# A change to a kernel

A Trainium2 kernel in raw Bass. Each change is traced through the code before it is run; then its result is given, and at the end why.

## The inputs

From the reference program:

~~~python
kernel_name = 'mk_adj_resnorm_d1_adj_r2_4123bd'
_drawn_inputs = setup_inputs
def setup_inputs(seed: int=0):
    np.random.seed(seed)
    _w = jnp.asarray
    def _rec_inputs():
        import jax
        import jax.numpy as jnp
        _gk = jax.random.key(seed)
        x = 7.22e-05 + 1 * jax.random.normal(jax.random.fold_in(_gk, 1), (64, 128, 128), jnp.float32)
        _w = (1.0 + jnp.arange(128, dtype=jnp.float32)) ** (-0.5)
        _w = _w / _w.mean()
        _pij = jnp.clip(0.015625 * _w[:, None] * _w[None, :], 0.0, 1.0)
        _a = jax.random.uniform(jax.random.fold_in(_gk, 2), (64, 128, 128)) < _pij
        _af = _a.astype(jnp.float32)
        adj = _af
        _nm = jnp.ones((64, 128), dtype=bool)
        nodemask = jnp.where(_nm, 1.0, 0.0).astype(jnp.float32)
        return (x, adj, nodemask)
    x, adj, nodemask = _rec_inputs()
    def _L0_gnn_setup():
        import jax, jax.numpy as jnp
        import numpy as np
        B, N, D, C, L = (64, 256, 128, 128, 5)
        EDGE_P = 0.02
        def _gru_cell(m, h, w_ih, w_hh, b_ih, b_hh):
            gi = m @ w_ih.T + b_ih
            gh = h @ w_hh.T + b_hh
            i_r, i_z, i_n = jnp.split(gi, 3, axis=-1)
            h_r, h_z, h_n = jnp.split(gh, 3, axis=-1)
            r = jax.nn.sigmoid(i_r + h_r)
            z = jax.nn.sigmoid(i_z + h_z)
            n = jnp.tanh(i_n + r * h_n)
            return (1.0 - z) * n + z * h
        key = jax.random.key(seed)
        ks = jax.random.split(key, 8)
        x = jax.random.normal(ks[0], (B, N, D), dtype=jnp.float32)
        adj = (jax.random.uniform(ks[1], (B, N, N)) < EDGE_P).astype(jnp.float32)
        mask = jnp.ones((B, N), dtype=jnp.float32)
        s = 1.0 / np.sqrt(C).astype(np.float32)
        weight = jax.random.uniform(ks[2], (L, C, C), minval=-s, maxval=s, dtype=jnp.float32)
        w_ih = jax.random.uniform(ks[3], (3 * C, C), minval=-s, maxval=s, dtype=jnp.float32)
        w_hh = jax.random.uniform(ks[4], (3 * C, C), minval=-s, maxval=s, dtype=jnp.float32)
        b_ih = jax.random.uniform(ks[5], (3 * C,), minval=-s, maxval=s, dtype=jnp.float32)
        b_hh = jax.random.uniform(ks[6], (3 * C,), minval=-s, maxval=s, dtype=jnp.float32)
        return dict(x=x, adj=adj, mask=mask, weight=weight, w_ih=w_ih, w_hh=w_hh, b_ih=b_ih, b_hh=b_hh)
    _L0_gnn_all = _L0_gnn_setup()
    _L0_gnn_in = {k: v for k, v in _L0_gnn_all.items() if k in ('weight', 'w_ih', 'w_hh', 'b_ih', 'b_hh')}
    del _L0_gnn_all
    return {'x': x, 'adj': adj, 'nodemask': nodemask, 'L0_gnn_weight': _L0_gnn_in['weight'], 'L0_gnn_w_ih': _L0_gnn_in['w_ih'], 'L0_gnn_w_hh': _L0_gnn_in['w_hh'], 'L0_gnn_b_ih': _L0_gnn_in['b_ih'], 'L0_gnn_b_hh': _L0_gnn_in['b_hh']}
def setup_inputs(seed=0):
    import zlib
    import numpy as np
    out = dict(_drawn_inputs(seed))
    spreads = {}
    factors = {}
    for name, (base, spread) in spreads.items():
        noise = np.random.default_rng([zlib.crc32(name.encode()), seed]).standard_normal(out[name].shape)
        drawn = base * np.exp(spread * noise) if base else spread * noise
        out[name] = jnp.asarray(drawn.astype(out[name].dtype))
    for name, factor in factors.items():
        out[name] = (out[name] * factor).astype(out[name].dtype)
    return out
~~~

## The kernel

This version passes the check below.

~~~python
import concourse.bass as bass
from concourse import mybir
from contextlib import ExitStack
def step_order(tiles, layers, lanes):
    per_lane = tiles // lanes
    rows = per_lane * layers + 1
    cells = {}
    for lane in range(lanes):
        row = 0
        for turn in range(per_lane):
            for layer in range(layers):
                if row == layers + lane:
                    cells[row, lane] = ("over", lane)
                    row += 1
                cells[row, lane] = ((lane, turn), layer)
                row += 1
    order, number = [], {}
    for row in range(rows):
        for lane in range(lanes):
            name, layer = cells[row, lane]
            order.append((number.setdefault(name, len(number)), layer))
    return order
def gated_graph_layers(
    nc: bass.Bass,
    x: bass.AP,
    xT: bass.AP,
    adj: bass.AP,
    weightT: bass.AP,
    w_T: bass.AP,
    columns: bass.AP,
    out: bass.AP,
):
    fp32 = mybir.dt.float32
    fp16 = mybir.dt.float16
    i32 = mybir.dt.int32
    ALU = mybir.AluOpType
    ACT = mybir.ActivationFunctionType
    AX = mybir.AxisListType
    GRAPHS, N, C = x.shape
    LAYERS = weightT.shape[0]
    GATES = 3
    PER_TILE = 4
    W = PER_TILE * N
    TILES = GRAPHS // PER_TILE
    LANES = 5
    LN_EPS = 1e-5
    GR, GZ, GN = 0, 1, 2
    EXP_ONE = float(1 << 23)
    TOP = 14
    ORDER = step_order(TILES, LAYERS, LANES)
    STEPS = len(ORDER)
    END = STEPS
    TILE = [t for t, _ in ORDER]
    LAYER = [l for _, l in ORDER]
    FIRST = {t: s for s, (t, l) in enumerate(ORDER) if l == 0}
    FINAL = {t: s for s, (t, l) in enumerate(ORDER) if l == LAYERS - 1}
    RANKED = sorted(range(TILES), key=lambda t: FINAL[t])
    PART_BUFS = 8
    SPLIT = LANES - 2
    def buf(step):
        return TILE[step] % PART_BUFS
    BEFORE = [max((p for p in range(s) if TILE[p] == TILE[s]), default=None) for s in range(STEPS)]
    BUF_BEFORE = [max((p for p in range(s) if buf(p) == buf(s)), default=None) for s in range(STEPS)]
    BUF_USES = [sum(buf(p) == buf(s) for p in range(s + 1)) for s in range(STEPS)]
    def done(step):
        return step + 1
    BATCHES = [(0, 1), (1, 2), (2, 5), (5, 8), (8, 11), (11, 14), (14, 16)]
    BATCH_OF = [b for b, (t0, t1) in enumerate(BATCHES) for _ in range(t0, t1)]
    LARGEST = {8: 5, 9: 6, 10: 7, 11: 8, 14: 9, 15: 10, 27: 11, 28: 12, 29: 13, 31: 14, 32: 15}
    SPREAD = {11: 3, 16: 4, 34: 5, 39: 6}
    PEAKS = {12: 3, 17: 4, 36: 5, 41: 6}
    EXPS = {12: 3, 17: 4, 36: 5, 41: 6}
    SIGMAS = {13: 3, 18: 4, 37: 5, 42: 6}
    PRODUCTS = {15: 3, 20: 4, 39: 5, 44: 6}
    START = {17: 5, 18: 6, 19: 7, 21: 8, 22: 9, 23: 10, 40: 11, 41: 12, 45: 13, 46: 14, 50: 15}
    ADJACENCY = {0: 2, 1: 3, 2: 4, 13: 5, 14: 6, 15: 7, 16: 8, 18: 9, 19: 10, 31: 11, 32: 12, 33: 13, 34: 14, 37: 15}
    FOLD = {2: 2, 4: 3, 6: 4}
    FOLD_HIGH = {3: 2, 5: 3, 7: 4}
    FOLD_LOW = {4: 2, 6: 3, 8: 4}
    TURN = {26: 0, 31: 1, 36: 2, 41: 3, 46: 4, 51: 5, 53: 6, 55: 7, 57: 8, 59: 9, 61: 10}
    TURN_EARLY = {77: 11, 78: 12, 79: 13}
    UNSCALE = {27: (0, (0, 1)), 28: (0, (2, 3)), 32: (1, (0, 1)), 33: (1, (2, 3)), 37: (2, (0, 1)), 38: (2, (2, 3)),
               42: (3, (0, 1)), 43: (3, (2, 3)), 47: (4, (0, 1)), 48: (4, (2, 3))}
    for _rank, _slot in ((5, 52), (6, 54), (7, 56), (8, 58), (9, 60), (10, 62)):
        UNSCALE[_slot] = (_rank, (0, 1, 2, 3))
    UNSCALE_LATE = {77: 11, 78: 12, 79: 13}
    RESIDUAL = {29: 0, 34: 1, 39: 2, 44: 3, 49: 4, 53: 5, 55: 6, 57: 7, 59: 8, 61: 9, 63: 10, 78: 11, 79: 12, 80: 13}
    STATS = {30: 0, 35: 1, 40: 2, 45: 3, 50: 4, 54: 5, 56: 6, 58: 7, 60: 8, 62: 9, 64: 10}
    NORM_BATCHES = [(0, 5), (5, 8), (8, 11), (11, 14), (14, 16)]
    NORM_BATCH_OF = [b for b, (r0, r1) in enumerate(NORM_BATCHES) for _ in range(r0, r1)]
    CHAIN = {51: (0, 0), 52: (0, 4), 53: (0, 8), 54: (0, 12), 59: (1, 0), 61: (1, 4), 63: (1, 8), 65: (1, 12),
             66: (2, 0), 67: (2, 4), 68: (2, 8), 69: (2, 12)}
    CHAIN_STAGES = 14
    NORMALIZE = {}
    _counts = {55: 1, 56: 3, 57: 1, 58: 3, 59: 1, 60: 3, 61: 1, 62: 3, 63: 1, 64: 3,
               66: 3, 67: 3, 68: 3, 69: 3, 70: 3, 71: 3, 72: 3, 73: 3}
    _next = 0
    for _slot, _count in _counts.items():
        NORMALIZE[_slot] = range(_next, _next + _count)
        _next += _count
    TAIL_RANK = _next // PER_TILE
    STORE = {next(s for s, cols in NORMALIZE.items() if 4 * r + 3 in cols) + 1: r for r in range(TAIL_RANK)}
    TAIL_DVE = {11: (), 12: (), 13: (), 14: (0, 1), 15: (0, 1)}
    TAIL_ACT = {11: (0, 1), 12: (0, 1), 13: (0, 1), 14: (2,), 15: (2,)}
    TAIL_POOL = {11: (2, 3), 12: (2, 3), 13: (2, 3), 14: (3,), 15: (3,)}
    LOAD_X = {0: 5, 1: 6, 2: 7, 3: 8, 4: 9, 5: 10, 17: 11, 18: 12, 19: 13, 20: 14, 21: 15}
    LOAD_ADJ = {6: 5, 7: 6, 8: 7, 9: 8, 10: 9, 11: 10, 22: 11, 23: 12, 24: 13, 25: 14, 26: 15}
    LOAD_NODES = {12: 0, 13: 1, 14: 2, 15: 3, 16: 4, 27: 5, 28: 6, 29: 7, 30: 8, 31: 9, 32: 10,
                  33: 11, 34: 12, 35: 13, 36: 14, 37: 15}
    ADJ_BUFS = 6
    ctx = ExitStack()
    with ctx:
        def sb(name, shape, dt=fp32):
            return ctx.enter_context(nc.sbuf_tensor(name, shape, dt))
        def ps(name):
            return ctx.enter_context(nc.psum_tensor(name, [128, W], fp32))
        def sem(name):
            return ctx.enter_context(nc.semaphore(name))
        wT_sb = sb("wT_sb", [128, LAYERS, C])
        w_sb = sb("w_sb", [128, 2, GATES * C])
        wih_sb, whh_sb = w_sb[:, 0, :], w_sb[:, 1, :]
        BIH, BHH, MASKS = 0, GATES, 2 * GATES
        columns_sb = sb("columns_sb", [128, MASKS + GRAPHS])
        bias_rz = sb("bias_rz", [128, 2])
        whh_hi = sb("whh_hi", [128, GATES * C], fp16)
        whh_lo = sb("whh_lo", [128, GATES * C], fp16)
        u_hi = [sb(f"u_hi{l}", [128, GATES * C], fp16) for l in range(LAYERS)]
        u_lo = [sb(f"u_lo{l}", [128, GATES * C], fp16) for l in range(LAYERS)]
        ident = sb("ident", [128, 128])
        col_no = sb("col_no", [128, 32])
        row_no = sb("row_no", [128, 32])
        warm = sb("warm", [128, 1])
        w_peak = sb("w_peak", [128, 3])
        w_peaks = sb("w_peaks", [128, 3])
        w_bound = sb("w_bound", [128, 1])
        w_exp = sb("w_exp", [128, 1], i32)
        omega = sb("omega", [128, 1])
        omega_u = sb("omega_u", [128, 1])
        w_cols = sb("w_cols", [128, 2])
        hT = [sb(f"hT{t}", [128, W]) for t in range(TILES)]
        nodes = [sb(f"nodes{t}", [128, W]) for t in range(TILES)]
        adj_sb = [sb(f"adj_sb{i}", [128, W]) for i in range(ADJ_BUFS)]
        A = [sb(f"A{t}", [128, W], fp16) for t in range(TILES)]
        NEG, SIG, BHN, INV, OUT, MSK = 0, 1, 2, 3, 4, 5
        scale = sb("scale", [128, TILES, MSK + PER_TILE])
        peak = sb("peak", [128, TILES])
        peaks = sb("peaks", [128, TILES])
        exps = sb("exps", [128, TILES], i32)
        h_parts = [sb(f"h_parts{i}", [128, 2 * W], fp16) for i in range(PART_BUFS)]
        h_nodes = [sb(f"h_nodes{i}", [128, 2 * W], fp16) for i in range(PART_BUFS)]
        g_hi = [sb(f"g_hi{i}", [128, W], fp16) for i in range(2)]
        g_lo = [sb(f"g_lo{i}", [128, W], fp16) for i in range(2)]
        r_sb = [sb(f"r_sb{i}", [128, W]) for i in range(2)]
        z_sb = [sb(f"z_sb{i}", [128, W]) for i in range(2)]
        t_sb = [sb(f"t_sb{i}", [128, W]) for i in range(2)]
        e_sb = [sb(f"e_sb{i}", [128, W]) for i in range(2)]
        plain = [sb(f"plain{i}", [128, W]) for i in range(2)]
        COLS = TILES * PER_TILE
        stats = sb("stats", [128, COLS, 6])
        mean_sum = sb("mean_sum", [128, COLS])
        mean_gap = sb("mean_gap", [128, COLS])
        square_sum = sb("square_sum", [128, COLS])
        var_eps = sb("var_eps", [128, COLS])
        gap_square = sb("gap_square", [128, COLS])
        minus_half = sb("minus_half", [128, COLS])
        rstd = sb("rstd", [128, COLS])
        newton = sb("newton", [128, COLS])
        shift = sb("shift", [128, COLS])
        P_hn, P_r, P_z, P_T = ps("P_hn"), ps("P_r"), ps("P_z"), ps("P_T")
        P_in = [ps("P_in0"), ps("P_in1")]
        P_agg = [ps("P_agg0"), ps("P_agg1")]
        s_w, s_weight, s_columns = sem("s_w"), sem("s_weight"), sem("s_columns")
        s_x = [sem(f"s_x{t}") for t in range(TILES)]
        s_adj = [sem(f"s_adj{t}") for t in range(TILES)]
        s_nodes = [sem(f"s_nodes{t}") for t in range(TILES)]
        s_node = [sem(f"s_node{i}") for i in range(PART_BUFS)]
        s_stored = sem("s_stored")
        s_spread, s_wspread, s_eye = sem("s_spread"), sem("s_wspread"), sem("s_eye")
        s_warm, s_ident, s_zeroed, s_bias = sem("s_warm"), sem("s_ident"), sem("s_zeroed"), sem("s_bias")
        s_fold, s_wpeak, s_wpeaks, s_wchain, s_omega = sem("s_fold"), sem("s_wpeak"), sem("s_wpeaks"), sem("s_wchain"), sem("s_omega")
        s_whh_hi, s_whh_lo, s_uhi, s_ulo, s_wcols = sem("s_whh_hi"), sem("s_whh_lo"), sem("s_uhi"), sem("s_ulo"), sem("s_wcols")
        s_hn, s_r, s_in, s_z, s_agg = sem("s_hn"), sem("s_r"), sem("s_in"), sem("s_z"), sem("s_agg")
        s_rsig, s_zsig, s_ntanh, s_ghi, s_hhi = sem("s_rsig"), sem("s_zsig"), sem("s_ntanh"), sem("s_ghi"), sem("s_hhi")
        s_t, s_u, s_v, s_h, s_glo = sem("s_t"), sem("s_u"), sem("s_v"), sem("s_h"), sem("s_glo")
        s_e, s_hlo = sem("s_e"), sem("s_hlo")
        s_A, s_peak, s_peaks, s_exps, s_sigmas, s_scale, s_start = (
            sem("s_A"), sem("s_peak"), sem("s_peaks"), sem("s_exps"), sem("s_sigmas"), sem("s_scale"), sem("s_start"))
        s_T, s_unscaled, s_total, s_finished, s_stats, s_chain, s_rstd = (
            sem("s_T"), sem("s_unscaled"), sem("s_total"), sem("s_finished"), sem("s_stats"), sem("s_chain"), sem("s_rstd"))
        s_norm, s_norm_dve, s_norm_act = sem("s_norm"), sem("s_norm_dve"), sem("s_norm_act")
        def gate(ap, g):
            return ap[:, g * C:(g + 1) * C]
        def graph(ap, b):
            return ap[:, b * N:(b + 1) * N]
        def hi(ap):
            return ap[:, 0:W]
        def lo(ap):
            return ap[:, W:2 * W]
        def column(ap, c):
            return ap[:, c:c + 1]
        def scale_col(step, c):
            return scale[:, TILE[step], c:c + 1]
        def turn_bank(rank):
            return {12: P_agg[0], 14: P_agg[1], 15: P_agg[0]}.get(rank, P_T)
        block = ctx.enter_context(nc.Block())
        @block.sync
        def _(sp):
            def load_x(t):
                sp.dma_start(hT[t][:, :].rearrange("c (b n) -> c b n", b=PER_TILE),
                             xT[t * PER_TILE:(t + 1) * PER_TILE, :, :].rearrange("b c n -> c b n")).then_inc(s_x[t], 16)
            def load_adjacency(t):
                if t >= ADJ_BUFS:
                    sp.wait_ge(s_A, t - ADJ_BUFS + 1)
                sp.dma_start(adj_sb[t % ADJ_BUFS][:, :].rearrange("i (b j) -> i b j", b=PER_TILE),
                             adj[t * PER_TILE:(t + 1) * PER_TILE, :, :].rearrange("b i j -> i b j")).then_inc(s_adj[t], 16)
            def load_nodes(t):
                sp.dma_start(nodes[t][:, :].rearrange("n (b c) -> n b c", b=PER_TILE),
                             x[t * PER_TILE:(t + 1) * PER_TILE, :, :].rearrange("b n c -> n b c")).then_inc(s_nodes[t], 16)
            def store(t):
                sp.dma_start(out[t * PER_TILE:(t + 1) * PER_TILE, :, :].rearrange("b n c -> n b c"),
                             nodes[t][:, :].rearrange("n (b c) -> n b c", b=PER_TILE)).then_inc(s_stored, 16)
            def to_nodes(step):
                sp.wait_ge(s_hlo, done(step))
                sp.dma_start_transpose(h_nodes[buf(step)][:, :].rearrange("n (b c) -> n b c", b=2 * PER_TILE),
                                       h_parts[buf(step)][:, :]).then_inc(s_node[buf(step)], 16)
            load_x(0)
            sp.dma_start(w_sb[:, :, :], w_T.rearrange("e (i g) -> e i g", i=2)).then_inc(s_w, 16)
            sp.dma_start(wT_sb[:, :, :], weightT.rearrange("l e d -> e l d")).then_inc(s_weight, 16)
            load_x(1)
            sp.dma_start(columns_sb[:, :], columns).then_inc(s_columns, 16)
            load_adjacency(0)
            load_x(2)
            load_x(3)
            load_adjacency(1)
            load_x(4)
            for t in range(2, LANES):
                load_adjacency(t)
            for step in range(SPLIT):
                to_nodes(step)
            for s in range(END):
                if s + SPLIT < STEPS:
                    to_nodes(s + SPLIT)
                if s in LOAD_X:
                    load_x(LOAD_X[s])
                if s in LOAD_ADJ:
                    load_adjacency(LOAD_ADJ[s])
                if s in LOAD_NODES:
                    load_nodes(LOAD_NODES[s])
                if s in STORE:
                    sp.wait_ge(s_norm, (STORE[s] + 1) * PER_TILE)
                    store(RANKED[STORE[s]])
            for i, rank in enumerate(range(TAIL_RANK, TILES)):
                sp.wait_ge(s_norm, TAIL_RANK * PER_TILE + sum(len(TAIL_POOL[r]) for r in range(TAIL_RANK, rank + 1)))
                sp.wait_ge(s_norm_act, i + 1)
                if TAIL_DVE[rank]:
                    sp.wait_ge(s_norm_dve, rank - 13)
                store(RANKED[rank])
            sp.wait_ge(s_stored, 16 * TILES)
        @block.tensor
        def _(pe):
            def three_pass(bank, w_hi, w_lo, m_hi, m_lo, first, last):
                nc.tensor.matmul(bank[:, :], w_hi, m_hi, start=first, stop=False)
                nc.tensor.matmul(bank[:, :], w_hi, m_lo, start=False, stop=False)
                return nc.tensor.matmul(bank[:, :], w_lo, m_hi, start=False, stop=last)
            def aggregate(step):
                t, b = TILE[step], buf(step)
                pe.wait_ge(s_node[b], 16 * BUF_USES[step])
                if LAYER[step] == 0:
                    pe.wait_ge(s_A, t + 1)
                if step >= 2:
                    pe.wait_ge(s_glo, done(step - 2))
                for q in range(PER_TILE):
                    nc.tensor.matmul(graph(P_agg[step % 2], q), graph(hi(h_nodes[b]), q), graph(A[t], q),
                                     start=True, stop=False)
                    mm = nc.tensor.matmul(graph(P_agg[step % 2], q), graph(lo(h_nodes[b]), q), graph(A[t], q),
                                          start=False, stop=True)
                mm.then_inc(s_agg, 1)
            def turn(rank):
                t = RANKED[rank]
                pe.wait_ge(s_h, done(FINAL[t]))
                if rank == 0:
                    pe.wait_ge(s_peaks, 5)
                elif rank in (12, 14):
                    pe.wait_ge(s_glo, done(STEPS - 2 if rank == 12 else STEPS - 1))
                else:
                    pe.wait_ge(s_peaks, min(7, 5 + (rank > 1) + (rank > 2)))
                    pe.wait_ge(s_unscaled, {13: 12, 15: 13}.get(rank, rank))
                for b in range(PER_TILE):
                    mm = nc.tensor.transpose(graph(turn_bank(rank), b), graph(hT[t], b), ident[:, :])
                mm.then_inc(s_T, 1)
            def spread(bank, batch):
                t0, t1 = BATCHES[batch]
                pe.wait_ge(s_peak, t1)
                for i, t in enumerate(range(t0, t1)):
                    mm = nc.tensor.transpose(graph(bank, i), column(peak, t).to_broadcast([128, 128]), ident[:, :])
                mm.then_inc(s_spread, 1)
            def fold(bank, l):
                nc.tensor.matmul(bank[:, 0:GATES * C], wT_sb[:, l, :], wih_sb, start=True, stop=True).then_inc(s_fold, 1)
            def slot(s):
                b, l = buf(s), LAYER[s]
                h = hi(h_parts[b]), lo(h_parts[b])
                g = g_hi[s % 2][:, :], g_lo[s % 2][:, :]
                pe.wait_ge(s_hlo, done(s))
                if s >= 1:
                    pe.wait_ge(s_rsig, done(s - 1))
                three_pass(P_r, gate(whh_hi, GR), gate(whh_lo, GR), *h, True, False)
                if s >= 1:
                    pe.wait_ge(s_t, done(s - 1))
                three_pass(P_hn, gate(whh_hi, GN), gate(whh_lo, GN), *h, True, True).then_inc(s_hn, 1)
                if TILE[s] == 0:
                    pe.wait_ge(s_ulo, l + 1)
                pe.wait_ge(s_glo, done(s))
                three_pass(P_r, gate(u_hi[l], GR), gate(u_lo[l], GR), *g, False, True).then_inc(s_r, 1)
                if s + 1 < STEPS:
                    aggregate(s + 1)
                if s in TURN_EARLY:
                    turn(TURN_EARLY[s])
                if s >= 1:
                    pe.wait_ge(s_zsig, done(s - 1))
                three_pass(P_z, gate(whh_hi, GZ), gate(whh_lo, GZ), *h, True, False)
                if s >= 2:
                    pe.wait_ge(s_h, done(s - 2))
                three_pass(P_in[s % 2], gate(u_hi[l], GN), gate(u_lo[l], GN), *g, True, True).then_inc(s_in, 1)
                three_pass(P_z, gate(u_hi[l], GZ), gate(u_lo[l], GZ), *g, False, True).then_inc(s_z, 1)
                if s in FOLD:
                    pe.wait_ge(s_ulo, FOLD[s])
                    fold(P_T, FOLD[s])
                if s in SPREAD:
                    if SPREAD[s] == 3:
                        pe.wait_ge(s_ulo, LAYERS)
                    else:
                        pe.wait_ge(s_peaks, SPREAD[s])
                        pe.wait_ge(s_unscaled, sum(slot < s for slot in TURN))
                    spread(P_T, SPREAD[s])
                if s in TURN:
                    turn(TURN[s])
            pe.wait_ge(s_ident, 1)
            spread(P_hn, 0)
            pe.wait_ge(s_wpeak, 1)
            for c in range(3):
                mm = nc.tensor.transpose(graph(P_r, c), column(w_peak, c).to_broadcast([128, 128]), ident[:, :])
            mm.then_inc(s_wspread, 1)
            pe.wait_ge(s_w, 16)
            pe.wait_ge(s_weight, 16)
            fold(P_in[1], 0)
            fold(P_T, 1)
            spread(P_z, 1)
            pe.wait_ge(s_peaks, 2)
            spread(P_z, 2)
            aggregate(0)
            pe.wait_ge(s_whh_lo, 1)
            pe.wait_ge(s_wpeaks, 1)
            pe.wait_ge(s_peaks, 3)
            for s in range(STEPS):
                slot(s)
            turn(14)
            turn(15)
        @block.scalar
        def _(act):
            def z_gate(step):
                if step >= 2:
                    act.wait_ge(s_e, done(step - 2))
                    act.wait_ge(s_v, done(step - 2))
                act.wait_ge(s_z, done(step))
                nc.scalar.activation(z_sb[step % 2][:, :], P_z[:, :], ACT.Sigmoid, bias=column(bias_rz, 1),
                                     scale=scale_col(step, OUT)).then_inc(s_zsig, 1)
            def r_gate(step):
                if LAYER[step] == 0:
                    act.wait_ge(s_scale, BATCH_OF[TILE[step]] + 1)
                act.wait_ge(s_r, done(step))
                if step >= 2:
                    act.wait_ge(s_t, done(step - 2))
                nc.scalar.activation(r_sb[step % 2][:, :], P_r[:, :], ACT.Sigmoid, bias=column(bias_rz, 0),
                                     scale=scale_col(step, OUT)).then_inc(s_rsig, 1)
            def n_gate(step):
                act.wait_ge(s_u, done(step))
                nc.scalar.activation(P_in[step % 2][:, :], P_in[step % 2][:, :], ACT.Tanh, bias=column(columns_sb, BIH + GN),
                                     scale=scale_col(step, OUT)).then_inc(s_ntanh, 1)
            def aggregate_high(step):
                act.wait_ge(s_agg, done(step))
                if step >= 2:
                    act.wait_ge(s_z, done(step - 2))
                nc.scalar.copy(g_hi[step % 2][:, :], P_agg[step % 2][:, :]).then_inc(s_ghi, 1)
            def state_high(step):
                if LAYER[step] == 0:
                    act.wait_ge(s_start, TILE[step] + 1)
                else:
                    act.wait_ge(s_h, done(BEFORE[step]))
                if BUF_BEFORE[step] is not None:
                    act.wait_ge(s_z, done(BUF_BEFORE[step]))
                nc.scalar.copy(hi(h_parts[buf(step)]), hT[TILE[step]][:, :]).then_inc(s_hhi, 1)
            def scaled_start(t):
                act.wait_ge(s_sigmas, BATCH_OF[t] + 1)
                nc.scalar.activation(hT[t][:, :], hT[t][:, :], ACT.Copy, scale=scale[:, t, SIG:SIG + 1]).then_inc(s_start, 1)
            def fold_high(bank, l):
                act.wait_ge(s_fold, l + 1)
                nc.scalar.activation(u_hi[l][:, :], bank[:, 0:GATES * C], ACT.Copy, scale=omega_u[:, :]).then_inc(s_uhi, 1)
            def unscale(rank, graphs):
                t = RANKED[rank]
                act.wait_ge(s_T, rank + 1)
                if rank >= 2:
                    act.wait_ge(s_total, rank - 1)
                for b in graphs:
                    ins = nc.scalar.activation(graph(plain[rank % 2], b), graph(turn_bank(rank), b), ACT.Copy,
                                               scale=scale[:, t, MSK + b:MSK + b + 1])
                if graphs[-1] == PER_TILE - 1:
                    ins.then_inc(s_unscaled, 1)
            act.wait_ge(s_warm, 1)
            nc.scalar.activation(r_sb[1][:, 0:1], warm[:, :], ACT.Sigmoid)
            scaled_start(0)
            state_high(0)
            act.wait_ge(s_omega, 1)
            nc.scalar.activation(whh_hi[:, :], whh_sb, ACT.Copy, scale=omega[:, :]).then_inc(s_whh_hi, 1)
            fold_high(P_in[1], 0)
            scaled_start(1)
            state_high(1)
            scaled_start(2)
            state_high(2)
            aggregate_high(0)
            fold_high(P_T, 1)
            scaled_start(3)
            scaled_start(4)
            act.wait_ge(s_bias, 1)
            for s in range(STEPS):
                if s >= 1:
                    z_gate(s - 1)
                    n_gate(s - 1)
                if s + SPLIT < STEPS:
                    state_high(s + SPLIT)
                r_gate(s)
                if s + 1 < STEPS:
                    aggregate_high(s + 1)
                if s in FOLD_HIGH:
                    fold_high(P_T, FOLD_HIGH[s])
                if s in START:
                    scaled_start(START[s])
                if s in UNSCALE:
                    unscale(*UNSCALE[s])
                if s in UNSCALE_LATE:
                    unscale(UNSCALE_LATE[s], range(PER_TILE))
            z_gate(END - 1)
            n_gate(END - 1)
            unscale(14, range(PER_TILE))
            for rank in range(TAIL_RANK, TILES):
                act.wait_ge(s_rstd, NORM_BATCH_OF[rank] + 1)
                y = nodes[RANKED[rank]]
                for b in TAIL_ACT[rank]:
                    col = rank * PER_TILE + b
                    ins = nc.scalar.activation(graph(y, b), graph(y, b), ACT.Identity, scale=column(rstd, col),
                                               bias=column(shift, col))
                ins.then_inc(s_norm_act, 1)
        @block.vector
        def _(dve):
            def minus_change(step):
                dve.wait_ge(s_ntanh, done(step))
                dve.wait_ge(s_zsig, done(step))
                nc.vector.scalar_tensor_tensor(out=P_in[step % 2][:, :], in0=z_sb[step % 2][:, :], scalar=-1.0,
                                               in1=P_in[step % 2][:, :], op0=ALU.add, op1=ALU.mult).then_inc(s_v, 1)
            def new_state(step):
                dve.wait_ge(s_v, done(step))
                dve.wait_ge(s_e, done(step))
                dve.wait_ge(s_hlo, done(step))
                nc.vector.scalar_tensor_tensor(out=hT[TILE[step]][:, :], in0=P_in[step % 2][:, :], scalar=scale_col(step, NEG),
                                               in1=e_sb[step % 2][:, :], op0=ALU.mult, op1=ALU.add).then_inc(s_h, 1)
            def reset_hidden(step):
                if LAYER[step] == 0:
                    dve.wait_ge(s_scale, BATCH_OF[TILE[step]] + 1)
                dve.wait_ge(s_hn, done(step))
                dve.wait_ge(s_rsig, done(step))
                nc.vector.scalar_tensor_tensor(out=t_sb[step % 2][:, :], in0=P_hn[:, :], scalar=scale_col(step, BHN),
                                               in1=r_sb[step % 2][:, :], op0=ALU.add, op1=ALU.mult).then_inc(s_t, 1)
            def candidate(step):
                dve.wait_ge(s_in, done(step))
                dve.wait_ge(s_t, done(step))
                nc.vector.tensor_tensor(P_in[step % 2][:, :], P_in[step % 2][:, :], t_sb[step % 2][:, :],
                                        ALU.add).then_inc(s_u, 1)
            def aggregate_low(step):
                dve.wait_ge(s_ghi, done(step))
                nc.vector.tensor_tensor(g_lo[step % 2][:, :], P_agg[step % 2][:, :], g_hi[step % 2][:, :],
                                        ALU.subtract).then_inc(s_glo, 1)
            def adjacency(t):
                dve.wait_ge(s_adj[t], 16)
                nc.vector.tensor_scalar(A[t][:, :], adj_sb[t % ADJ_BUFS][:, :], 0.0, 1.0 / N, ALU.not_equal,
                                        ALU.mult).then_inc(s_A, 1)
            def largest(t):
                dve.wait_ge(s_x[t], 16)
                nc.vector.tensor_reduce(column(peak, t), hT[t][:, :], AX.X, ALU.max,
                                        apply_absolute_value=True).then_inc(s_peak, 1)
            def peaks_of(bank, batch):
                t0, t1 = BATCHES[batch]
                dve.wait_ge(s_spread, batch + 1)
                nc.vector.tensor_reduce(peaks[:, t0:t1], bank[:, 0:(t1 - t0) * 128].rearrange("p (c k) -> p c k", c=t1 - t0),
                                        AX.X, ALU.max).then_inc(s_peaks, 1)
            def exponents(batch):
                t0, t1 = BATCHES[batch]
                dve.wait_ge(s_peaks, batch + 1)
                nc.vector.tensor_scalar(exps[:, t0:t1], peaks[:, t0:t1].bitcast(i32), 127.0 * EXP_ONE, 1.0 / EXP_ONE,
                                        ALU.max, ALU.mult).then_inc(s_exps, 1)
            def sigmas(batch):
                t0, t1 = BATCHES[batch]
                dve.wait_ge(s_exps, batch + 1)
                nc.vector.tensor_scalar(scale[:, t0:t1, SIG].bitcast(i32), exps[:, t0:t1], -EXP_ONE,
                                        (254 + TOP) * EXP_ONE, ALU.mult, ALU.add)
                nc.vector.tensor_scalar(scale[:, t0:t1, NEG].bitcast(i32), exps[:, t0:t1], -EXP_ONE,
                                        (254 + TOP - 256) * EXP_ONE, ALU.mult, ALU.add)
                nc.vector.tensor_scalar(scale[:, t0:t1, INV].bitcast(i32), exps[:, t0:t1], EXP_ONE,
                                        -TOP * EXP_ONE, ALU.mult, ALU.add).then_inc(s_sigmas, 1)
            def fold_low(bank, l):
                dve.wait_ge(s_uhi, l + 1)
                nc.vector.scalar_tensor_tensor(out=u_lo[l][:, :], in0=bank[:, 0:GATES * C], scalar=omega_u[:, :],
                                               in1=u_hi[l][:, :], op0=ALU.mult, op1=ALU.subtract).then_inc(s_ulo, 1)
            def finish(rank, graphs):
                t = RANKED[rank]
                dve.wait_ge(s_nodes[t], 16)
                dve.wait_ge(s_T, rank + 1)
                for b in graphs:
                    ins = nc.vector.scalar_tensor_tensor(out=graph(nodes[t], b), in0=graph(turn_bank(rank), b),
                                                         scalar=scale[:, t, MSK + b:MSK + b + 1], in1=graph(nodes[t], b),
                                                         op0=ALU.mult, op1=ALU.add)
                    ins.then_inc(s_finished, 1)
            def row_stats(rank, graphs, finished=False):
                if not finished:
                    dve.wait_ge(s_total, rank + 1)
                else:
                    dve.wait_ge(s_finished, graphs[-1] + 1)
                for b in graphs:
                    ins = nc.vector.bn_stats(stats[:, rank * PER_TILE + b, :], graph(nodes[RANKED[rank]], b))
                if graphs[-1] == PER_TILE - 1:
                    ins.then_inc(s_stats, 1)
            def norm_stage(batch, i):
                r0, r1 = NORM_BATCHES[batch]
                c = slice(r0 * PER_TILE, r1 * PER_TILE)
                if i == 0:
                    dve.wait_ge(s_stats, r1)
                    even, odd = stats[:, c, 1], stats[:, c, 4]
                    nc.vector.tensor_tensor(square_sum[:, c], stats[:, c, 2], stats[:, c, 5], ALU.add)
                    nc.vector.tensor_tensor(mean_sum[:, c], even, odd, ALU.add)
                    nc.vector.tensor_tensor(mean_gap[:, c], even, odd, ALU.subtract).then_inc(s_chain, 1)
                    return
                dve.wait_ge(s_chain, batch * (CHAIN_STAGES - 1) + i)
                if i == 1:
                    nc.vector.tensor_scalar(var_eps[:, c], square_sum[:, c], 1.0 / C, LN_EPS, ALU.mult, ALU.add)
                    ins = nc.vector.tensor_tensor(gap_square[:, c], mean_gap[:, c], mean_gap[:, c], ALU.mult)
                elif i == 2:
                    ins = nc.vector.scalar_tensor_tensor(out=var_eps[:, c], in0=gap_square[:, c], scalar=0.25,
                                                         in1=var_eps[:, c], op0=ALU.mult, op1=ALU.add)
                elif i == 3:
                    nc.vector.tensor_scalar(minus_half[:, c], var_eps[:, c], -0.5, None, ALU.mult)
                    ins = nc.vector.tensor_scalar(rstd[:, c].bitcast(i32), var_eps[:, c].bitcast(i32), -0.5,
                                                  float(0x5F3759DF), ALU.mult, ALU.add)
                elif i < CHAIN_STAGES - 1:
                    if i % 3 == 1:
                        ins = nc.vector.tensor_tensor(newton[:, c], rstd[:, c], rstd[:, c], ALU.mult)
                    elif i % 3 == 2:
                        ins = nc.vector.tensor_tensor(newton[:, c], newton[:, c], minus_half[:, c], ALU.mult)
                    else:
                        ins = nc.vector.scalar_tensor_tensor(out=rstd[:, c], in0=newton[:, c], scalar=1.5, in1=rstd[:, c],
                                                             op0=ALU.add, op1=ALU.mult)
                else:
                    ins = nc.vector.scalar_tensor_tensor(out=shift[:, c], in0=mean_sum[:, c], scalar=-0.5, in1=rstd[:, c],
                                                         op0=ALU.mult, op1=ALU.mult)
                ins.then_inc(s_chain if i < CHAIN_STAGES - 1 else s_rstd, 1)
            def eyed(ins, count):
                ins.then_inc(s_eye, 1)
                dve.wait_ge(s_eye, count)
            def w_chained(ins, count):
                ins.then_inc(s_wchain, 1)
                dve.wait_ge(s_wchain, count)
            nc.vector.memset(warm[:, :], 1.0).then_inc(s_warm, 1)
            eyed(nc.vector.memset(col_no[:, 0:1], 0.0), 1)
            for i in range(5):
                eyed(nc.vector.tensor_scalar(col_no[:, 1 << i:2 << i], col_no[:, 0:1 << i], float(1 << i), None, ALU.add), i + 2)
            eyed(nc.vector.transpose(row_no[:, :], col_no[:, :]), 7)
            dve.wait_ge(s_zeroed, 1)
            for q in range(0, 128, 32):
                ins = nc.vector.tensor_scalar(ident[q:q + 32, q:q + 32], col_no[q:q + 32, :], row_no[q:q + 32, 0:1],
                                              None, ALU.is_equal)
            ins.then_inc(s_ident, 1)
            largest(0)
            dve.wait_ge(s_w, 16)
            nc.vector.tensor_reduce(w_peak[:, 0:2], w_sb[:, :, :], AX.X, ALU.max, apply_absolute_value=True)
            peaks_of(P_hn, 0)
            exponents(0)
            sigmas(0)
            dve.wait_ge(s_weight, 16)
            nc.vector.tensor_reduce(w_peak[:, 2:3], wT_sb[:, :, :], AX.XY, ALU.max,
                                    apply_absolute_value=True).then_inc(s_wpeak, 1)
            largest(1)
            dve.wait_ge(s_wspread, 1)
            nc.vector.tensor_reduce(w_peaks[:, :], P_r[:, 0:3 * 128].rearrange("p (c k) -> p c k", c=3), AX.X,
                                    ALU.max).then_inc(s_wpeaks, 1)
            dve.wait_ge(s_wpeaks, 1)
            w_chained(nc.vector.scalar_tensor_tensor(out=w_bound[:, :], in0=w_peaks[:, 2:3], scalar=float(N * C),
                                                     in1=w_peaks[:, 0:1], op0=ALU.mult, op1=ALU.mult), 1)
            w_chained(nc.vector.tensor_tensor(w_bound[:, :], w_bound[:, :], w_peaks[:, 1:2], ALU.max), 2)
            w_chained(nc.vector.tensor_scalar(w_bound[:, :], w_bound[:, :], 2.0 ** -60, None, ALU.max), 3)
            w_chained(nc.vector.tensor_scalar(w_exp[:, :], w_bound[:, :].bitcast(i32), 1.0 / EXP_ONE, None, ALU.mult), 4)
            nc.vector.tensor_scalar(omega[:, :].bitcast(i32), w_exp[:, :], -EXP_ONE, (254 + TOP) * EXP_ONE, ALU.mult, ALU.add)
            w_chained(nc.vector.tensor_scalar(w_cols[:, 1:2].bitcast(i32), w_exp[:, :], EXP_ONE, -TOP * EXP_ONE,
                                              ALU.mult, ALU.add), 5)
            nc.vector.tensor_scalar(omega_u[:, :], omega[:, :], float(N), None, ALU.mult).then_inc(s_omega, 1)
            dve.wait_ge(s_columns, 16)
            nc.vector.tensor_tensor(w_cols[:, 0:1], column(columns_sb, BHH + GN), omega[:, :], ALU.mult).then_inc(s_wcols, 1)
            peaks_of(P_z, 1)
            exponents(1)
            sigmas(1)
            for t in range(2, LANES):
                largest(t)
            dve.wait_ge(s_whh_hi, 1)
            nc.vector.scalar_tensor_tensor(out=whh_lo[:, :], in0=whh_sb, scalar=omega[:, :], in1=whh_hi[:, :],
                                           op0=ALU.mult, op1=ALU.subtract).then_inc(s_whh_lo, 1)
            fold_low(P_in[1], 0)
            adjacency(0)
            peaks_of(P_z, 2)
            exponents(2)
            sigmas(2)
            adjacency(1)
            aggregate_low(0)
            fold_low(P_T, 1)
            for s in range(END):
                if s >= 1:
                    minus_change(s - 1)
                if s in ADJACENCY:
                    adjacency(ADJACENCY[s])
                if s in FOLD_LOW:
                    fold_low(P_T, FOLD_LOW[s])
                if s in PEAKS:
                    peaks_of(P_T, PEAKS[s])
                if s in STATS:
                    row_stats(STATS[s], (0, 1))
                if s in CHAIN:
                    batch, first = CHAIN[s]
                    for i in (first, first + 1):
                        norm_stage(batch, i)
                reset_hidden(s)
                if s + 1 < STEPS:
                    aggregate_low(s + 1)
                else:
                    row_stats(12, (0, 1, 2, 3))
                candidate(s)
                if s >= 1:
                    new_state(s - 1)
                if s == END - 2:
                    row_stats(11, (0, 1, 2, 3))
                if s in LARGEST:
                    largest(LARGEST[s])
                if s in EXPS:
                    exponents(EXPS[s])
                if s in SIGMAS:
                    sigmas(SIGMAS[s])
                if s in STATS:
                    row_stats(STATS[s], (2, 3))
                if s in CHAIN:
                    batch, first = CHAIN[s]
                    for i in range(first + 2, min(first + 4, CHAIN_STAGES)):
                        norm_stage(batch, i)
            minus_change(END - 1)
            new_state(END - 1)
            row_stats(13, (0, 1, 2, 3))
            early, late = len(NORM_BATCHES) - 2, len(NORM_BATCHES) - 1
            for b in range(PER_TILE):
                norm_stage(early, b)
                finish(15, (b,))
            for b in range(PER_TILE):
                norm_stage(early, PER_TILE + b)
                row_stats(15, (b,), finished=True)
            for b in range(PER_TILE):
                norm_stage(early, 2 * PER_TILE + b)
                row_stats(14, (b,))
            for i in range(3 * PER_TILE, CHAIN_STAGES):
                norm_stage(early, i)
            for i in range(CHAIN_STAGES):
                norm_stage(late, i)
            for rank in (14, 15):
                dve.wait_ge(s_rstd, NORM_BATCH_OF[rank] + 1)
                y = nodes[RANKED[rank]]
                for b in TAIL_DVE[rank]:
                    col = rank * PER_TILE + b
                    ins = nc.vector.tensor_scalar(graph(y, b), graph(y, b), column(rstd, col), column(shift, col),
                                                  ALU.mult, ALU.add)
                ins.then_inc(s_norm_dve, 1)
        @block.gpsimd
        def _(pool):
            def keep_part(step):
                pool.wait_ge(s_zsig, done(step))
                if step >= 2:
                    pool.wait_ge(s_h, done(step - 2))
                nc.gpsimd.tensor_tensor(e_sb[step % 2][:, :], z_sb[step % 2][:, :], hT[TILE[step]][:, :],
                                        ALU.mult).then_inc(s_e, 1)
            def state_low(step):
                pool.wait_ge(s_hhi, done(step))
                nc.gpsimd.tensor_tensor(lo(h_parts[buf(step)]), hT[TILE[step]][:, :], hi(h_parts[buf(step)]),
                                        ALU.subtract).then_inc(s_hlo, 1)
            def products(batch):
                t0, t1 = BATCHES[batch]
                pool.wait_ge(s_sigmas, batch + 1)
                for t in range(t0, t1):
                    nc.gpsimd.tensor_tensor(scale[:, t, BHN:OUT + 1:2], scale[:, t, SIG:INV + 1:2], w_cols[:, :], ALU.mult)
                    ins = nc.gpsimd.tensor_scalar(scale[:, t, MSK:MSK + PER_TILE],
                                                  columns_sb[:, MASKS + t * PER_TILE:MASKS + (t + 1) * PER_TILE],
                                                  scale[:, t, INV:INV + 1], None, ALU.mult)
                ins.then_inc(s_scale, 1)
            def residual(rank):
                t = RANKED[rank]
                pool.wait_ge(s_nodes[t], 16)
                pool.wait_ge(s_unscaled, rank + 1)
                nc.gpsimd.tensor_tensor(nodes[t][:, :], plain[rank % 2][:, :], nodes[t][:, :], ALU.add).then_inc(s_total, 1)
            def normalize(col):
                rank, b = divmod(col, PER_TILE)
                y = nodes[RANKED[rank]]
                pool.wait_ge(s_rstd, NORM_BATCH_OF[rank] + 1)
                nc.gpsimd.tensor_scalar(graph(y, b), graph(y, b), column(rstd, col), column(shift, col),
                                        ALU.mult, ALU.add).then_inc(s_norm, 1)
            nc.gpsimd.memset(ident[:, :], 0.0).then_inc(s_zeroed, 1)
            state_low(0)
            pool.wait_ge(s_columns, 16)
            nc.gpsimd.tensor_tensor(bias_rz[:, :], columns_sb[:, BIH:BIH + 2], columns_sb[:, BHH:BHH + 2],
                                    ALU.add).then_inc(s_bias, 1)
            pool.wait_ge(s_wcols, 1)
            products(0)
            state_low(1)
            products(1)
            state_low(2)
            products(2)
            for s in range(END + 1):
                if s >= 1 and s <= END - 1:
                    keep_part(s - 1)
                if s + SPLIT < STEPS:
                    state_low(s + SPLIT)
                if s in PRODUCTS:
                    products(PRODUCTS[s])
                if s in RESIDUAL:
                    residual(RESIDUAL[s])
                for col in NORMALIZE.get(s, ()):
                    normalize(col)
            keep_part(END - 1)
            residual(14)
            for rank in range(TAIL_RANK, TILES):
                for b in TAIL_POOL[rank]:
                    normalize(rank * PER_TILE + b)
def kernel(x, adj, nodemask, L0_gnn_weight, L0_gnn_w_ih, L0_gnn_w_hh, L0_gnn_b_ih, L0_gnn_b_hh):
    import numpy as np
    import concourse.bacc as bacc
    from concourse import mybir as mb
    from concourse.bass_utils import run_bass_kernel_spmd
    x = np.asarray(x)
    c = x.shape[2]
    laid_out = {
        "x": x,
        "xT": x.transpose(0, 2, 1),
        "adj": np.asarray(adj),
        "weightT": np.asarray(L0_gnn_weight).transpose(0, 2, 1),
        "w_T": np.concatenate([np.asarray(L0_gnn_w_ih).T, np.asarray(L0_gnn_w_hh).T], axis=1),
        "columns": np.concatenate([np.asarray(L0_gnn_b_ih).reshape(3, c).T, np.asarray(L0_gnn_b_hh).reshape(3, c).T,
                                   np.asarray(nodemask).T], axis=1),
    }
    nc = bacc.Bacc("TRN2", target_bir_lowering=False, num_devices=1)
    arrays, args = {}, []
    for name, a in laid_out.items():
        a = np.ascontiguousarray(a)
        arrays[f"in_{name}"] = a
        args.append(nc.dram_tensor(f"in_{name}", a.shape, mb.dt.from_np(a.dtype), kind="ExternalInput").ap())
    args.append(nc.dram_tensor("out_h", x.shape, mb.dt.from_np(x.dtype), kind="ExternalOutput").ap())
    gated_graph_layers(nc, *args)
    r = run_bass_kernel_spmd(nc, [arrays], core_ids=[0])
    return r.results[0]["out_h"]
~~~

## The check

Each version is built for the chip and then run in the instruction-level simulator with its race detector on. The run must end, and the outputs must be finite and agree with the reference within bounds. A version can fail by a data race, a semaphore race, a deadlock, NaN or inf, wrong values, a read of memory that it has not written, or a refusal by the build. The simulator fills memory that was never written with NaN and refuses most reads of bytes that still belong to an earlier tile.

## Change 1, to the kernel above

~~~diff
--- before.py
+++ after.py
@@ -66,34 +66,34 @@
         return step + 1
     BATCHES = [(0, 1), (1, 2), (2, 5), (5, 8), (8, 11), (11, 14), (14, 16)]
     BATCH_OF = [b for b, (t0, t1) in enumerate(BATCHES) for _ in range(t0, t1)]
-    LARGEST = {8: 5, 9: 6, 10: 7, 11: 8, 14: 9, 15: 10, 27: 11, 28: 12, 29: 13, 31: 14, 32: 15}
-    SPREAD = {11: 3, 16: 4, 34: 5, 39: 6}
-    PEAKS = {12: 3, 17: 4, 36: 5, 41: 6}
-    EXPS = {12: 3, 17: 4, 36: 5, 41: 6}
-    SIGMAS = {13: 3, 18: 4, 37: 5, 42: 6}
-    PRODUCTS = {15: 3, 20: 4, 39: 5, 44: 6}
-    START = {17: 5, 18: 6, 19: 7, 21: 8, 22: 9, 23: 10, 40: 11, 41: 12, 45: 13, 46: 14, 50: 15}
-    ADJACENCY = {0: 2, 1: 3, 2: 4, 13: 5, 14: 6, 15: 7, 16: 8, 18: 9, 19: 10, 31: 11, 32: 12, 33: 13, 34: 14, 37: 15}
+    LARGEST = {8: 5, 9: 6, 10: 7, 11: 8, 14: 9, 15: 10, 19: 11, 20: 12, 21: 13, 22: 14, 23: 15}
+    SPREAD = {11: 3, 16: 4, 22: 5, 24: 6}
+    PEAKS = {12: 3, 17: 4, 23: 5, 25: 6}
+    EXPS = {12: 3, 17: 4, 23: 5, 25: 6}
+    SIGMAS = {13: 3, 18: 4, 24: 5, 26: 6}
+    PRODUCTS = {15: 3, 20: 4, 27: 5, 28: 6}
+    START = {15: 5, 17: 6, 19: 7, 21: 8, 22: 9, 23: 10, 29: 11, 32: 12, 35: 13, 38: 14, 41: 15}
+    ADJACENCY = {0: 2, 1: 3, 2: 4, 9: 5, 10: 6, 11: 7, 14: 8, 15: 9, 16: 10, 27: 11, 28: 12, 31: 13, 33: 14, 34: 15}
     FOLD = {2: 2, 4: 3, 6: 4}
     FOLD_HIGH = {3: 2, 5: 3, 7: 4}
     FOLD_LOW = {4: 2, 6: 3, 8: 4}
-    TURN = {26: 0, 31: 1, 36: 2, 41: 3, 46: 4, 51: 5, 53: 6, 55: 7, 57: 8, 59: 9, 61: 10}
+    TURN = {26: 0, 29: 1, 32: 2, 35: 3, 38: 4, 51: 5, 53: 6, 55: 7, 57: 8, 59: 9, 61: 10}
     TURN_EARLY = {77: 11, 78: 12, 79: 13}
-    UNSCALE = {27: (0, (0, 1)), 28: (0, (2, 3)), 32: (1, (0, 1)), 33: (1, (2, 3)), 37: (2, (0, 1)), 38: (2, (2, 3)),
-               42: (3, (0, 1)), 43: (3, (2, 3)), 47: (4, (0, 1)), 48: (4, (2, 3))}
+    UNSCALE = {27: (0, (0, 1)), 28: (0, (2, 3)), 30: (1, (0, 1)), 31: (1, (2, 3)), 33: (2, (0, 1)), 34: (2, (2, 3)),
+               36: (3, (0, 1)), 37: (3, (2, 3)), 39: (4, (0, 1)), 40: (4, (2, 3))}
     for _rank, _slot in ((5, 52), (6, 54), (7, 56), (8, 58), (9, 60), (10, 62)):
         UNSCALE[_slot] = (_rank, (0, 1, 2, 3))
     UNSCALE_LATE = {77: 11, 78: 12, 79: 13}
-    RESIDUAL = {29: 0, 34: 1, 39: 2, 44: 3, 49: 4, 53: 5, 55: 6, 57: 7, 59: 8, 61: 9, 63: 10, 78: 11, 79: 12, 80: 13}
-    STATS = {30: 0, 35: 1, 40: 2, 45: 3, 50: 4, 54: 5, 56: 6, 58: 7, 60: 8, 62: 9, 64: 10}
-    NORM_BATCHES = [(0, 5), (5, 8), (8, 11), (11, 14), (14, 16)]
+    RESIDUAL = {29: 0, 32: 1, 35: 2, 38: 3, 41: 4, 53: 5, 55: 6, 57: 7, 59: 8, 61: 9, 63: 10, 78: 11, 79: 12, 80: 13}
+    STATS = {30: 0, 33: 1, 36: 2, 39: 3, 42: 4, 54: 5, 56: 6, 58: 7, 60: 8, 62: 9, 64: 10}
+    NORM_BATCHES = [(0, 5), (5, 11), (11, 14), (14, 16)]
     NORM_BATCH_OF = [b for b, (r0, r1) in enumerate(NORM_BATCHES) for _ in range(r0, r1)]
-    CHAIN = {51: (0, 0), 52: (0, 4), 53: (0, 8), 54: (0, 12), 59: (1, 0), 61: (1, 4), 63: (1, 8), 65: (1, 12),
-             66: (2, 0), 67: (2, 4), 68: (2, 8), 69: (2, 12)}
+    CHAIN = {43: (0, 0), 44: (0, 2), 45: (0, 4), 46: (0, 6), 47: (0, 8), 48: (0, 10), 49: (0, 12),
+             65: (1, 0), 66: (1, 2), 67: (1, 4), 68: (1, 6), 69: (1, 8), 70: (1, 10), 71: (1, 12)}
     CHAIN_STAGES = 14
     NORMALIZE = {}
-    _counts = {55: 1, 56: 3, 57: 1, 58: 3, 59: 1, 60: 3, 61: 1, 62: 3, 63: 1, 64: 3,
-               66: 3, 67: 3, 68: 3, 69: 3, 70: 3, 71: 3, 72: 3, 73: 3}
+    _counts = {50: 3, 51: 3, 52: 3, 53: 1, 54: 3, 55: 1, 56: 3, 57: 1, 58: 2,
+               72: 3, 73: 3, 74: 3, 75: 3, 76: 3, 77: 4, 78: 3, 79: 2}
     _next = 0
     for _slot, _count in _counts.items():
         NORMALIZE[_slot] = range(_next, _next + _count)
@@ -279,11 +279,10 @@
                 t = RANKED[rank]
                 pe.wait_ge(s_h, done(FINAL[t]))
                 if rank == 0:
-                    pe.wait_ge(s_peaks, 5)
+                    pe.wait_ge(s_peaks, 7)
                 elif rank in (12, 14):
                     pe.wait_ge(s_glo, done(STEPS - 2 if rank == 12 else STEPS - 1))
                 else:
-                    pe.wait_ge(s_peaks, min(7, 5 + (rank > 1) + (rank > 2)))
                     pe.wait_ge(s_unscaled, {13: 12, 15: 13}.get(rank, rank))
                 for b in range(PER_TILE):
                     mm = nc.tensor.transpose(graph(turn_bank(rank), b), graph(hT[t], b), ident[:, :])
@@ -330,7 +329,6 @@
                         pe.wait_ge(s_ulo, LAYERS)
                     else:
                         pe.wait_ge(s_peaks, SPREAD[s])
-                        pe.wait_ge(s_unscaled, sum(slot < s for slot in TURN))
                     spread(P_T, SPREAD[s])
                 if s in TURN:
                     turn(TURN[s])
@@ -620,23 +618,27 @@
             for s in range(END):
                 if s >= 1:
                     minus_change(s - 1)
-                if s in ADJACENCY:
-                    adjacency(ADJACENCY[s])
                 if s in FOLD_LOW:
                     fold_low(P_T, FOLD_LOW[s])
                 if s in PEAKS:
                     peaks_of(P_T, PEAKS[s])
                 if s in STATS:
                     row_stats(STATS[s], (0, 1))
-                if s in CHAIN:
-                    batch, first = CHAIN[s]
-                    for i in (first, first + 1):
-                        norm_stage(batch, i)
                 reset_hidden(s)
                 if s + 1 < STEPS:
                     aggregate_low(s + 1)
                 else:
                     row_stats(12, (0, 1, 2, 3))
+                if s in ADJACENCY:
+                    adjacency(ADJACENCY[s])
+                if s in EXPS:
+                    exponents(EXPS[s])
+                if s in SIGMAS:
+                    sigmas(SIGMAS[s])
+                if s in CHAIN:
+                    batch, first = CHAIN[s]
+                    for i in (first, first + 1):
+                        norm_stage(batch, i)
                 candidate(s)
                 if s >= 1:
                     new_state(s - 1)
@@ -644,16 +646,8 @@
                     row_stats(11, (0, 1, 2, 3))
                 if s in LARGEST:
                     largest(LARGEST[s])
-                if s in EXPS:
-                    exponents(EXPS[s])
-                if s in SIGMAS:
-                    sigmas(SIGMAS[s])
                 if s in STATS:
                     row_stats(STATS[s], (2, 3))
-                if s in CHAIN:
-                    batch, first = CHAIN[s]
-                    for i in range(first + 2, min(first + 4, CHAIN_STAGES)):
-                        norm_stage(batch, i)
             minus_change(END - 1)
             new_state(END - 1)
             row_stats(13, (0, 1, 2, 3))
~~~

### Trace

1. Hunks in order.
   - Slot tables: `LARGEST`, `SPREAD`, `PEAKS`, `EXPS`, `SIGMAS`, `PRODUCTS`, `START` and `ADJACENCY` get earlier slots. They touch `peak`, `peaks`, `exps`, `scale`, `hT`, `A` and bank `P_T`.
   - `TURN`, `UNSCALE`, `RESIDUAL` and `STATS` move ranks 1 to 4 earlier. They touch `P_T`, `plain`, `nodes`, `stats`, `s_T`, `s_unscaled`, `s_total`, `s_stats`.
   - `NORM_BATCHES` goes from five batches to four. `CHAIN` now holds two stages per slot. `_counts` is rewritten, and `NORMALIZE`, `TAIL_RANK` and `STORE` derive from it.
   - `turn`: rank 0 waits for `s_peaks` 7, and the other ranks lose their `s_peaks` wait.
   - `slot`: the spread loses its `s_unscaled` wait.
   - Vector loop: `adjacency`, `exponents`, `sigmas` and the chain sit between `aggregate_low` and `candidate`. The second chain block is gone.

2. Step order. `step_order(16, 5, 5)` gives per_lane 3, rows 16 and STEPS 80, with step = 5*row + lane. Tiles 0-4 start at steps 0-4 and end at 20-24. Row 5 starts tiles 5-9 (steps 25-29), tile 10 starts at 30, and tiles 11-15 start at 55-59. The over tile 5 ends at 49, tile 10 at 50, tiles 6-9 at 51-54, tiles 11-15 at 75-79. `RANKED` is 0,1,2,3,4,5,10,6,7,8,9,11..15.

3. Scale chain for batches 5 and 6. `largest(11..15)` run at Vector slots 19-23 and wait for `s_x[t]`; the loads are issued at SP slots 17-21. Could that cycle? SP slot 21 waits for `s_hlo` of step 24, which needs `state_high(24)` on `s_h` of step 19, written at Vector slot 20. That precedes slot 23, so no cycle.
   `spread(P_T, 5)` at PE slot 22 needs `s_peak` 14, met by `largest(13)` at Vector slot 21. `peaks_of` at Vector slot 23 needs `s_spread` 6, which that spread gives. `spread(6)` at PE slot 24 needs `s_peak` 16 (Vector slot 23) and `s_peaks` 6 (Vector slot 23). `peaks_of(6)` at slot 25 follows.

4. `P_T` after the removed waits. Removed: `pe.wait_ge(s_unscaled, ...)` before a spread. All spreads now sit at slots 11, 16, 22, 24, and the first turn is at 26, so no unread turn is in the bank. Each spread still has `pe.wait_ge(s_peaks, SPREAD[s])`, which covers the previous spread's reader. Turn 0 waits for `s_peaks` 7, after the last `peaks_of`. Turns 1 and later are behind that wait on the same queue, and `s_unscaled >= rank` covers the ScalarE reader. No bank conflict opens.

5. Consumers of scale. `START[15]` = tile 5 needs `s_sigmas` 4, given at Vector slot 13; `state_high(25)` at slot 22 needs `s_start` 6. Tiles 8-10 at 21-23 need sigmas of slot 18. Tile 11 at 29 needs slot 24's; tiles 14 and 15 at 38 and 41 need slot 26's. `scaled_start` overwrites `hT`, but `s_sigmas` comes after `largest` of the same batch. `products` at 27 and 28 follow sigmas at 24 and 26, before `r_gate(55)`.

6. Adjacency. `adjacency(5)` at slot 9 reads a load issued at SP slot 6. `load_adjacency(10)` at slot 11 waits for `s_A` 5, met at slot 2. `load_adjacency(15)` at 26 waits for `s_A` 10, met at slot 15 by tile 9. `aggregate(30)` wants `s_A` 11, met at slot 16. These hold.

7. Early ranks. Turn 1 at 29 needs `s_unscaled` 1 (ScalarE slot 28). Turns 2, 3, 4 at 32, 35, 38 need the unscales that end at 31, 34, 37. `plain` reuse: unscale 2 at 33 waits for `s_total` 1 (Pool 29); unscale 3 at 36 for 2 (Pool 32); unscale 4 at 39 for 3 (Pool 35). `row_stats` at 33, 36, 39, 42 wait for `s_total` of residuals at 32, 35, 38, 41. No cycle.

8. Norm chain. Batch 0 runs stages 0-13 at slots 43-49, two per slot, and needs `s_stats` 5 from slot 42. Batch 1 (ranks 5-10) runs at 65-71 and needs `s_stats` 11 from slot 64. Chain waits are `batch * 13 + i`, matching 13 increments per batch. The tail uses `early` = 2 and `late` = 3, ranks 11-13 and 14-15. All fourteen stages of every batch are reached.

9. Normalize columns. Slots 50-58 take 3+3+3+1+3+1+3+1+2 = 20, columns 0-19. Slots 72-79 take 3,3,3,3,3,4,3,2 = 24. Total 44, so `TAIL_RANK` is 11. In detail: 72: 20-22, 73: 23-25, 74: 26-28, 75: 29-31, 76: 32-34, 77: 35-38, 78: 39-41, 79: 42-43. The `s_rstd` waits are met from Vector slots 49 and 71.

10. Does every rank get a store? `STORE` keys are the slot holding column 4r+3, plus 1. Ranks 0-4 have columns 3, 7, 11, 15, 19 at slots 51, 52, 54, 56, 58, so keys 52, 53, 55, 57, 59. Ranks 5-9 have columns 23, 27, 31, 35, 39 at 73, 74, 75, 77, 78, so keys 74, 75, 76, 78, 79. Rank 10 has column 43 at slot 79, so its key is 80.
    The SP loop is `for s in range(END)` with END 80, so its last s is 79. Key 80 is never looked up. Formerly column 43 was at slot 73 and the key was 74.

11. Could another line store rank 10? The tail loop is `enumerate(range(TAIL_RANK, TILES))`, ranks 11-15 only. So SP issues 10 stores in the loop and 5 in the tail, 15 in all, each `then_inc(s_stored, 16)`: 240. The queue ends with `sp.wait_ge(s_stored, 16 * TILES)`, which is 256. Nothing else increments `s_stored`. The wait never passes.

12. Other tail waits: `s_norm` reaches 44 plus the Pool tail counts, unaffected by the missing store.

13. Weighing. Tile 9 (rank 10) is never stored, and SP waits for 256 with at most 240, on every schedule. The missing output would also be wrong, but the run cannot end, so the hang is met first. No race was found in the moved work. The forecast is a hang at the last SP wait.

Verdict before the run: it deadlocks (chance of passing: 3 in 100).

### Result

The version deadlocked.

~~~text
DeadlockException: Deadlock detected!
simulate(): machine quiescent with 5 timeline(s) still parked — deadlock:
  Core 0: SP is stuck at I-6773 (UnconditionalBranch, just after kernel.py:220): s_stored (Sem159) is 240 and must be >= 256. Everything found on this core that adds to it has run; SP I-309 (DMACopy, kernel.py:220) is the last in program order.
  Core 0: PE is stuck at I-6781 (EventSemaphore, just after kernel.py:288): barrier_Pool_Activation_PE_DVE_SP_release (Sem97) is 0 and must be >= 1. PL I-6788 (EventSemaphore) would add 4, but comes 1 instruction after I-6787, where PL is stuck.
  Core 0: DVE is stuck at I-6783 (EventSemaphore, just after kernel.py:673): barrier_Pool_Activation_PE_DVE_SP_release (Sem97) is 0 and must be >= 1. PL I-6788 (EventSemaphore) would add 4, but comes 1 instruction after I-6787, where PL is stuck.
  Core 0: ACT is stuck at I-6779 (EventSemaphore, just after kernel.py:447): barrier_Pool_Activation_PE_DVE_SP_release (Sem97) is 0 and must be >= 1. PL I-6788 (EventSemaphore) would add 4, but comes 1 instruction after I-6787, where PL is stuck.
  Core 0: PL is stuck at I-6787 (EventSemaphore, just after kernel.py:706): barrier_Pool_Activation_PE_DVE_SP_gather (Sem96) is 3 and must be >= 4. SP I-6784 (Drain, just after kernel.py:220) would add 1, but comes 1 instruction after I-6773, where SP is stuck.
~~~

## Trying a fix

Steps 10 and 11 found this fault: SP is stuck with `s_stored` at 240 against 256 because `STORE` key 80 lies outside `range(END)`. A repair must visit that key; extending the SP loop, like Pool's `range(END + 1)`, keeps the new normalize slots.

~~~diff
--- before.py
+++ after.py
@@ -238,5 +238,5 @@
             for step in range(SPLIT):
                 to_nodes(step)
-            for s in range(END):
+            for s in range(END + 1):
                 if s + SPLIT < STEPS:
                     to_nodes(s + SPLIT)
~~~

At slot 80 only the `STORE` lookup matches, since `to_nodes` is guarded and the load tables end earlier. SP waits for `s_norm` 44, reached by Pool slot 79, then stores rank 10 before the tail. Sixteen stores give 256. The new wait depends on no later SP work. The remaining risk is a fault that shows only once the run ends, such as wrong values in a moved batch; the trace found none, so a pass is likely. Chance of passing: 93 in 100.

The patched version passed the check.

The pass confirms that the run ends with all checks met; no version was run on a chip. The patch cures the fault: rank 10 is now stored. It gives up no part of the change and adds only that store's `s_norm` wait, ahead of the tail stores. The try's "A repair must visit that key" is too strict, since the key can be moved instead. `_counts` could put column 43 in slot 78, which gives key 79. Column 39 would then have to leave slot 78, for example for slot 77 with column 35 moved from slot 77 to slot 76, because rank 9 already has key 79 and rank 8 key 78, and the dictionary keeps only the later entry of one key. No run tested this.

## Why change 1 failed

The deciding rule is code arithmetic: a table derived by adding one, as `STORE` is, must have all its keys inside the loop that looks them up. The lines were safe before because column 43 fell in slot 73. A chip would hang too: the Trainium skill's hang-debugging page names an unsatisfiable semaphore wait as a usual cause. Not run there.

The trace in hindsight. The forecast was right, and by the real cause. Steps 9 to 11 decided it.

Step 4 is false in "Each spread still has `pe.wait_ge(s_peaks, SPREAD[s])`". The spread at slot 11 has value 3 and takes `pe.wait_ge(s_ulo, LAYERS)` instead; only those at 16, 22 and 24 have the quoted wait.

The same step's "`s_unscaled >= rank`" is also too broad for turns 1 and later: `{13: 12, 15: 13}.get(rank, rank)` makes rank 13 wait for 12 and rank 15 for 13, and ranks 12 and 14 wait for `s_glo` instead. `P_T` stays covered, since ranks 12, 14 and 15 use `P_agg` banks and 12 covers the readers of ranks 0 to 11.

The result settles the missing store, and the patched version's pass shows that the simulator found no race or cycle in the moved work.

To carry over. When slot tables are retuned and another table is derived from them by adding one, compute the largest derived key and check that the loop that looks it up reaches it, and that no two entries share a key. Then multiply the stores really issued by their increment and compare with the final wait.
